# Equivariant graph message passing followed by a mixture-of-experts feed-forward layer

A Trainium2 kernel in raw Bass, and a series of changes to it. Each change is traced through the code, then its result is given.

The kernel sorts 41250 edges into 20 buckets and 344 tiles: the vector and scalar engines fill rings of one-hot rows (`tile_oh`, `slot_oh`), and PE multiplies 323 columns of them into `ps_inv`. Beside that it builds a node table in `tab_sb`, which SP stores to `table_d`. The main loop gathers records and source rows by indirect DMA from Pool, forms edge weights on PE over banks seeded from `c_rep`, multiplies them on the vector engine, and adds each tile's sums into `sums`. Large regions are reused: `region_s` holds `x_sb` and `tab_sb` and then `sums`, while `region_r` holds `scan`, then the one-hot rings, then expert weights. Engines run separate programs, and within each Block hand-counted semaphores order the handovers between them.

## The inputs

The reference program's inputs, by name, type and shape:

~~~text
x: float32 [1250, 512]
src: int32 [41250]
dst: int32 [41250]
edge_attr_20: float32 [41250, 20]
edge_attr_3: float32 [41250, 3]
edge_weight: float32 [41250]
L0_gnn_W_in2f_s: float32 [128, 128]
L0_gnn_W_in2f_v: float32 [128, 128]
L0_gnn_Wf1: float32 [20, 128]
L0_gnn_bf1: float32 [128]
L0_gnn_Wf2: float32 [128, 768]
L0_gnn_bf2: float32 [768]
L0_gnn_W1_s: float32 [256, 128]
L0_gnn_W1_v: float32 [256, 128]
L0_gnn_W2_s: float32 [128, 128]
L0_gnn_W2_v: float32 [128, 128]
L0_ffn_Wg: float32 [512, 8]
L0_ffn_W1: float32 [8, 512, 1024]
L0_ffn_b1: float32 [8, 1024]
L0_ffn_W2: float32 [8, 1024, 512]
L0_ffn_b2: float32 [8, 512]
~~~

## The kernel

This version passes the check below. Parts that the changes do not touch are left out, as marked.

~~~python
import math
from contextlib import ExitStack
import numpy as np
import concourse.bass as bass
from concourse import mybir
from concourse.alu_op_type import AluOpType as ALU
F32 = mybir.dt.float32
I32 = mybir.dt.int32
BF16 = mybir.dt.bfloat16
F16 = mybir.dt.float16
ACT = mybir.ActivationFunctionType
AX = mybir.AxisListType
P = 128
NODES, HID, FDIM, EDGES, RBF = 1250, 512, 128, 41250, 20
BLOCKS = 10
BP = NODES // BLOCKS
BUCKETS = 20
WIDE = 64
NCOLS = -(-EDGES // P)
PADDED = NCOLS * P
TAIL = -(-(PADDED - EDGES) // P)
PLANES = 5
QUAD = 4
TILES = -(-((EDGES + BUCKETS * (P - 1)) // P) // QUAD) * QUAD
QUADS = TILES // QUAD
TCOLS = -(-TILES // P)
OH_RING = 16
BESIDE = 12
POSITIVE = -(-NCOLS // 2)
LEAST = 46
FRACTION = 7
SIGN = 256
FAR = 4
def column(n):
    return n // 2 + POSITIVE * (n % 2)
RING = 3
GRING = 6
PRING = 4
SRING = 2
BODIES = QUADS // RING
REC = 32
PARTS = 4
R_W, R_VEC, R_LOCAL, R_DST = 20, 21, 24, 25
MAGIC = 12582912.0
INVALID = 64.0
EPS = 1e-5
LOG2 = math.log(2.0)
Y0 = 1.0 / math.sqrt(4.0 * math.pi)
Y1 = math.sqrt(3.0 / (4.0 * math.pi))
EXPERTS, FFN = 8, 1024
CAP = max(NODES * 2 // EXPERTS, 1)
RCH = 3
RP = CAP // RCH
HK, FK = HID // P, FFN // P
SEARCH, UNROLL = 15, 5
TOK = 6
W_A, W_Q, W_D, W_B = range(4)
P_A, P_D, P_Q, P_B, PRODS = 0, 1, 4, 5, 8
SUM_A, SUM_D0, SUM_C0, SUM_B = 0, 1, 4, 7
SUMS = 8 * BP
class Chain:
    def __init__(self, eng, sem, n=0):
        self.eng, self.sem, self.n = eng, sem, n
    def add(self, ins):
        self.n += 1
        ins.then_inc(self.sem, 1)
    def wait(self):
        self.eng.wait_ge(self.sem, self.n)
    def __call__(self, ins):
        self.add(ins)
        self.wait()
def hold(eng, semaphore, value, passed):
    eng.wait_ge(semaphore, value)
    eng.sem_inc(passed, 1)
def build(nc, x, src, rec_in, w_s, w_v, wf1, bf1, wf2, bf2, w1s, w1v, w2s, w2v,
          wg, wu, bu, wd, bd, out):
    ctx = ExitStack()
    with ctx:
        def sb(name, shape, dtype=F32):
            return ctx.enter_context(nc.sbuf_tensor(name, shape, dtype))
        def sem(name):
            return ctx.enter_context(nc.semaphore(name))
        table_d = nc.dram_tensor("table_d", [NODES, HID], F32, kind="Internal").ap()
        rec_d = nc.dram_tensor("rec_d", [1 + PADDED, REC], F32, kind="Internal").ap()
        xn_d = nc.dram_tensor("xn_d", [NODES, HID], F32, kind="Internal").ap()
        region_u = sb("region_u", [P, NCOLS * REC])
        region_r = sb("region_r", [P, 2 * HK * FFN])
        region_s = sb("region_s", [P, 2 * BLOCKS * HID])
        region_x = sb("region_x", [P, BLOCKS * HID])
        unsorted = region_u[:, :].rearrange("p (j r) -> p j r", r=REC)
        x_sb = region_s[:, 0:BLOCKS * HID].rearrange("p (t h) -> p t h", t=BLOCKS)
        tab_sb = region_s[:, BLOCKS * HID:2 * BLOCKS * HID].rearrange("p (t h) -> p t h", t=BLOCKS)
        sums = region_s[:, 0:BUCKETS * HID]
        sums_t = region_u[:, 0:BLOCKS * SUMS]
        x1 = region_x[0:BP, :].rearrange("p (t h) -> p t h", t=BLOCKS)
        def by_bucket(flat):
            return flat.rearrange("p (b j) -> p b j", b=BUCKETS)
        masks = region_x[:, 0:BUCKETS * NCOLS // 2].bitcast(BF16)
        at_planes = BUCKETS * NCOLS // 2
        planes = region_x[:, at_planes:at_planes + PLANES * NCOLS].rearrange("p (k j) -> p k j", k=PLANES)
        squares = region_x[:, 0:4 * NCOLS].rearrange("p (k j) -> p k j", k=4)
        target, local, bucket, bad, place = (planes[:, k, :] for k in range(PLANES))
        scan = region_r[:, 0:BUCKETS * NCOLS]
        at_slots = OH_RING * TILES // 2
        at_far = at_slots + OH_RING * P // 2
        tile_oh = region_r[:, 0:at_slots].bitcast(BF16).rearrange("p (g t) -> p g t", g=OH_RING)
        slot_oh = region_r[:, at_slots:at_far].bitcast(BF16).rearrange("p (g s) -> p g s", g=OH_RING)
        far = region_r[:, at_far:at_far + FAR * P // 2].bitcast(BF16).rearrange("p (g s) -> p g s", g=FAR)
        gath = sb("gath", [P, GRING, HID])
        prod = sb("prod", [P, PRING, PRODS, FDIM])
        oneh = sb("oneh", [P, PRING, 4, WIDE])
# ... lines 112 to 114 left out
        soft = sb("soft", [P, 2, QUAD * P])
        c_rep = sb("c_rep", [P, 4 * FDIM])
        h_flat = h_t[:, :, :].rearrange("p a b -> p (a b)")
        src_i = soft[:, 0, 0:NCOLS].bitcast(I32)
# ... lines 119 to 122 left out
        cnt, before, total, off, ends, tiles, upto, base, row_at = (
            h_flat[:, k * BUCKETS:(k + 1) * BUCKETS] for k in range(9))
        at_map = 9 * BUCKETS
        bucket_le = h_flat[:, at_map:at_map + TCOLS * BUCKETS].rearrange("p (k b) -> p k b", k=TCOLS)
        ident = sb("ident", [P, P])
        lower = sb("lower", [P, P])
# ... lines 129 to 154 left out
        PS = ctx.enter_context(nc.psum_tensor("PS", [P, 8, 512], F32))
        ps_w = [PS[:, bank, :] for bank in (2, 3, 5, 6)]
        ps_h = PS[:, 4, :]
        ps_t = PS[:, 7, 0:P]
        ps_c = PS[:, 5, 0:2 * BUCKETS]
        ps_inv = PS[:, 1, 0:TILES]
        ps_d = PS[:, 7, :]
# ... lines 162 to 168 left out
        pe_passed = sem("pe_passed")
        s_null = sem("s_null")
        s_vec = sem("s_vec")
        s_recd = sem("s_recd")
# ... lines 173 to 179 left out
        s_tabe = sem("s_tabe")
        s_table = sem("s_table")
        s_wready = sem("s_wready")
        s_cps = sem("s_cps")
# ... lines 184 to 192 left out
        s_mapped = sem("s_mapped")
        s_zero = sem("s_zero")
        recs_in = [sem(f"recs_in{r}") for r in range(RING)]
        rows_in = [sem(f"rows_in{g}") for g in range(GRING)]
# ... lines 197 to 258 left out
        GROUP = 4
        xn_t = [at[:, 0:HK * GROUP * BP].rearrange("p (k n) -> p k n", k=HK) for at in (prod_f, gath_f[:, 2 * 4 * BP:])]
        logits_t = region_s[0:EXPERTS, BLOCKS * HID:BLOCKS * HID + NODES]
        bu_raw = sb("bu_raw", [EXPERTS * FK, P])
        bu_col = sb("bu_col", [P, EXPERTS * FK])
        xn = region_s[0:BP, 0:BLOCKS * HID].rearrange("p (t h) -> p t h", t=BLOCKS)
        up_w = [r[:, 0:HK * FFN].rearrange("p (k f) -> p k f", k=HK) for r in (region_u, region_r)]
        dn_w = [r[:, HK * FFN:2 * HK * FFN].rearrange("p (k h) -> p k h", k=FK) for r in (region_u, region_r)]
# ... lines 267 to 269 left out
        rank_oh = region_s[0:BP, at_oh:at_oh + BLOCKS * CAP // 2].bitcast(BF16).rearrange("p (t r) -> p t r", t=BLOCKS)
        ex_rows = region_x[0:RP, 0:2 * RCH * HID].rearrange("p (a c h) -> p a c h", a=2, c=RCH)
        bd_sb = region_x[0:RP, 2 * RCH * HID:2 * RCH * HID + 2 * HID].rearrange("p (a h) -> p a h", a=2)
        y_sb = gath_f[0:RP, :].rearrange("p (a c h) -> p a c h", a=2, c=RCH)
        GE = BLOCKS * EXPERTS
# ... lines 275 to 293 left out
        def load_up(sp, e, slot, part):
            k = HK // PARTS
            rows = wu[bass.ds(e, 1), part * k * P:(part + 1) * k * P, :].rearrange("a (k p) f -> p (a k) f", p=P)
            sp.dma_start(up_w[slot][:, part * k:(part + 1) * k, :], rows).then_inc(w_up[slot], 16)
        def load_down(sp, e, slot, part):
            k = FK // PARTS
            rows = wd[bass.ds(e, 1), part * k * P:(part + 1) * k * P, :].rearrange("a (k p) h -> p (a k) h", p=P)
            sp.dma_start(dn_w[slot][:, part * k:(part + 1) * k, :], rows).then_inc(w_dn[slot], 16)
        with nc.Block() as block:
            @block.sync
            def _(sp):
                sp.dma_start(src_i, src).then_inc(s_src, 16)
                sp.dma_start(unsorted, rec_in).then_inc(s_edges, 16)
                sp.dma_start(x_sb[0:BP], x.rearrange("(p t) h -> p t h", t=BLOCKS)).then_inc(s_x, 16)
                sp.wait_ge(s_wready, 1)
                for to, of in ((w_in[:, 0, :], w_s), (w_in[:, 1, :], w_v),
                               *((wf1_sb[k * REC:k * REC + RBF, k, :], wf1) for k in range(QUAD)),
                               (wf2_raw, wf2[:, 0:4 * FDIM]),
                               (bf2_raw, bf2.rearrange("(a n) -> a n", a=1)[:, 0:4 * FDIM].to_broadcast(
                                   [96, 4 * FDIM])),
                               (b1col[:, 0:1], bf1.rearrange("(p a) -> p a", a=1)),
                               (w1_sb[:, 0], w1s.rearrange("(f k) c -> f k c", k=2)),
                               (w1_sb[:, 1], w1v.rearrange("(f k) c -> f k c", k=2)),
                               (w2_sb[:, 0, :], w2s), (w2_sb[:, 1, :], w2v),
                               (wg_sb[:, :, :], wg.rearrange("(k p) e -> p k e", p=P))):
                    sp.dma_start(to, of).then_inc(s_small, 16)
                sp.wait_ge(s_null, 1)
                sp.dma_start(rec_d[0:1, :], null[0:1, :]).then_inc(s_recd, 16)
                sp.wait_ge(s_vec, 1)
                sp.dma_start(rec_d[1:1 + PADDED].rearrange("(p j) r -> p j r", p=P), unsorted).then_inc(s_recd, 16)
                for t in range(0, BLOCKS, 2):
                    sp.wait_ge(s_tabe, t + 2)
                    sp.dma_start(table_d.rearrange("(p t) h -> p t h", t=BLOCKS)[:, t:t + 2, :],
                                 tab_sb[0:BP, t:t + 2, :]).then_inc(s_table, 16)
                sp.dma_start(bu_raw[:, :], bu.rearrange("e (k f) -> (e k) f", f=P)).then_inc(s_bu, 16)
                for t in range(0, BLOCKS, 2):
                    sp.wait_ge(prod_ready, 8 * QUAD + 2 * QUAD * t)
                    sp.dma_start(x1[:, t:t + 2, :], x.rearrange("(p t) h -> p t h", t=BLOCKS)[:, t:t + 2, :]
                                 ).then_inc(s_x1, 16)
                for part in range(2 * PARTS):
                    sp.wait_ge(prod_ready, (32 + 3 * part) * QUAD)
                    (load_up, load_down)[part // PARTS](sp, 1, 1, part % PARTS)
            @block.gpsimd
            def _(pool):
                link = Chain(pool, s_pool)
                nc.gpsimd.iota(iota_i[:, :], pattern=[[1, TILES]], base=0, channel_multiplier=0).then_inc(s_const, 1)
                for at, n, base_ in ((0, POSITIVE, LEAST), (POSITIVE, NCOLS - POSITIVE, SIGN + LEAST),
                                     (NCOLS, POSITIVE, SIGN + LEAST)):
                    nc.gpsimd.iota(name_i[:, at:at + n], pattern=[[1 << FRACTION, n]], base=base_ << FRACTION,
                                   channel_multiplier=1).then_inc(s_const, 1)
                nc.gpsimd.iota(tile_i[:, :], pattern=[[P, TCOLS]], base=0, channel_multiplier=1).then_inc(s_const, 1)
                link(nc.gpsimd.memset(lower[:, :], 1.0))
                nc.gpsimd.affine_select(out=lower[:, :], in_=lower[:, :], compare_op=ALU.is_gt, fill=0.0,
                                        base=0, pattern=[[1, P]], channel_multiplier=-1).then_inc(s_const, 1)
                nc.gpsimd.memset(ones[:, :], 1.0).then_inc(s_const, 1)
                nc.gpsimd.memset(null[:, :], 0.0).then_inc(s_null, 1)
                link(nc.gpsimd.memset(ident[:, :], 0.0))
                nc.gpsimd.affine_select(out=ident[:, :], in_=ident[:, :], compare_op=ALU.not_equal, fill=1.0,
                                        base=0, pattern=[[-1, P]], channel_multiplier=1).then_inc(s_const, 1)
                pool.wait_ge(s_table, 16 * (BLOCKS // 2))
                nc.gpsimd.memset(sums, 0.0).then_inc(s_zero, 1)
                def gather_record(t):
                    q, k = t // QUAD, t % QUAD
                    if q >= RING:
                        hold(pool, prod_ready, t - RING * QUAD + 1, pool_passed)
                        pool.wait_ge(ohy_ready, t - RING * QUAD + 1)
                    nc.gpsimd.indirect_dma_start(
                        out=recs[:, q % RING, k, :], out_offset=None, in_=rec_d,
                        in_offset=bass.IndirectOffsetOnAxis(ap=inv_i[:, t:t + 1], axis=0),
                        bounds_check=PADDED, oob_is_err=False).then_inc(recs_in[q % RING], 16)
                def gather_source(t):
                    q, k = t // QUAD, t % QUAD
                    if k == 0:
                        hold(pool, recs_in[q % RING], 16 * QUAD * (q // RING + 1), pool_passed)
                    if t >= GRING:
                        hold(pool, prod_ready, t - GRING + 1, pool_passed)
                    nc.gpsimd.indirect_dma_start(
                        out=gath[:, t % GRING, :], out_offset=None, in_=table_d,
                        in_offset=bass.IndirectOffsetOnAxis(
                            ap=recs[:, q % RING, k, R_DST:R_DST + 1].bitcast(I32), axis=0),
                        bounds_check=NODES - 1, oob_is_err=False).then_inc(rows_in[t % GRING], 16)
                pool.wait_ge(s_recd, 32)
                hold(pool, i_ready, 1, pool_passed)
                pool.wait_ge(s_wready, 2)
                for t in range(GRING):
                    gather_record(t)
                for t in range(TILES):
                    if t + GRING < TILES:
# ... lines 382 to 384 left out
            def _(act):
                def evacuate_x(t):
                    act.wait_ge(s_xt, t + 1)
                    nc.scalar.copy(prod[:, t % 2, 0:4, 0:BP],
                                   PS[:, 2 + t % 2, 0:4 * BP].rearrange("p (k n) -> p k n", k=4)).then_inc(s_xte, 1)
                def evacuate_table(t):
                    act.wait_ge(s_tab, t + 1)
                    nc.scalar.copy(tab_sb[0:BP, t, :], PS[0:BP, 6 + t % 2, :]).then_inc(s_tabe, 1)
# ... lines 393 to 400 left out
                def slot_one_hot(m):
                    n = 2 * m
                    j = column(n)
                    act.wait_ge(i_far, m + 1)
                    if n >= OH_RING:
                        act.wait_ge(i_done, n - OH_RING + 1)
                    nc.scalar.activation(slot_oh[:, n % OH_RING, :], far[:, m % FAR, :], ACT.Relu, bias=name[:, j:j + 1],
                                         scale=minus_name[:, j:j + 1]).then_inc(i_slot, 1)
                def slot_columns(first, last):
                    turns = range(first // 2, -(-last // 2))
                    for m in turns:
                        distance(m)
                        if m > turns[0]:
                            slot_one_hot(m - 1)
                    slot_one_hot(turns[-1])
                act.wait_ge(s_sq, 1)
                nc.scalar.activation(squares[:, 0, :], squares[:, 3, :], ACT.Sqrt).then_inc(s_rt, 1)
                act.wait_ge(s_sq, 2)
                nc.scalar.activation(rstd[0:BP, 1, :], rstd[0:BP, 0, :], ACT.Sqrt).then_inc(s_rt, 1)
                evacuate_x(0)
                evacuate_x(1)
                for t in range(BLOCKS):
                    evacuate_table(t)
                    if t + 2 < BLOCKS:
                        evacuate_x(t + 2)
                    slot_columns(BESIDE * t, BESIDE * (t + 1))
                slot_columns(BESIDE * BLOCKS, NCOLS)
                nc.scalar.preload_act_table_set("natural_log_exp_and_others")
                act.wait_ge(s_wready, 2)
                act.sem_inc(rec_t_ready, 1)
                act.wait_ge(s_cps, 3)
                nc.scalar.copy(c_rep[:, :], ps_d).then_inc(s_cps, 1)
                def evacuate_records(q, r):
                    act.wait_ge(t_done, q + 1)
                    nc.scalar.copy(rec_t[:, r, :], ps_t).then_inc(rec_t_ready, 1)
                def size_of_z(q):
                    act.wait_ge(m1_done, q + 1)
                    nc.scalar.activation(soft[:, 0, :], ps_h, ACT.Abs, bias=b1col[:, 0:1]).then_inc(soft_chain, 1)
                def exp_of_z(q):
                    act.wait_ge(soft_chain, 2 * q + 1)
                    nc.scalar.activation(soft[:, 0, :], soft[:, 0, :], ACT.Exp, scale=-1.0).then_inc(soft_chain, 1)
                def log_of_z(q, first=False):
                    act.wait_ge(soft_chain, 2 * q + 2)
                    if not first:
                        act.wait_ge(h_ready, q)
                    nc.scalar.activation(soft[:, 1, :], soft[:, 0, :], ACT.Ln, bias=1.0).then_inc(ln_ready, 1)
                def scaled_one_hots(t, r, k, slot):
                    act.wait_ge(oh_ready, t + 1)
                    for i in range(3):
                        last = nc.scalar.activation(oneh[:, slot, 1 + i, :], oneh[:, slot, 0, :], ACT.Copy,
                                                    scale=recs[:, r, k, R_VEC + i:R_VEC + i + 1])
                    last.then_inc(ohy_ready, 1)
                def seed(t, slot):
                    act.wait_ge(prod_ready, t - PRING + 1)
                    nc.scalar.copy(ps_w[slot], c_rep[:, :]).then_inc(seeded, 1)
                def step(q, r, ahead=True):
                    nxt, t = (r + 1) % RING, QUAD * q + QUAD
                    if not ahead:
                        return
# ... lines 460 to 483 left out
            def _(dve):
                link = Chain(dve, s_v)
                def newton_rsqrt(out_, v, root, tmp):
                    link(nc.vector.reciprocal(out_, root))
                    link(nc.vector.tensor_tensor(tmp, out_, out_, ALU.mult))
                    link(nc.vector.tensor_tensor(tmp, tmp, v, ALU.mult))
                    link(nc.vector.tensor_scalar(tmp, tmp, -0.5, 1.5, ALU.mult, ALU.add))
                    link(nc.vector.tensor_tensor(out_, out_, tmp, ALU.mult))
                def rounded(out_, in_, scale, shift):
                    link(nc.vector.tensor_scalar(out_, in_, scale, shift, ALU.mult, ALU.add))
                    link(nc.vector.tensor_scalar(out_, out_, MAGIC, None, ALU.add))
                    link(nc.vector.tensor_scalar(out_, out_, MAGIC, None, ALU.subtract))
                tail = slice(NCOLS - TAIL, NCOLS)
                def count_edges():
                    link(nc.vector.tensor_copy(target, src_i))
                    rounded(local, target, 1.0 / BUCKETS, -0.475)
                    link(nc.vector.scalar_tensor_tensor(out=bucket, in0=local, scalar=-float(BUCKETS), in1=target,
                                                        op0=ALU.mult, op1=ALU.add))
                    link(nc.vector.tensor_scalar(bad[:, tail], target[:, tail], NODES - 0.5, INVALID, ALU.is_ge, ALU.mult))
                    link(nc.vector.tensor_tensor(bucket[:, tail], bucket[:, tail], bad[:, tail], ALU.add))
                    for b in range(BUCKETS):
                        link.add(nc.vector.tensor_scalar(by_bucket(masks)[:, b, :], bucket, float(b), None, ALU.is_equal))
                    link.wait()
                    link(nc.vector.tensor_tensor_scan(scan, masks, masks, 0.0, ALU.add, ALU.bypass))
                    link(nc.vector.tensor_copy(ends, by_bucket(scan)[:, :, NCOLS - 1]))
                    link.add(nc.vector.tensor_copy(cnt[:, 0:1], ends[:, 0:1]))
                    link.add(nc.vector.tensor_tensor(cnt[:, 1:], ends[:, 1:], ends[:, :-1], ALU.subtract))
                    link.wait()
                    dve.sem_inc(s_tot, 1)
                def place_buckets():
                    dve.wait_ge(s_base, 1)
                    link(nc.vector.tensor_copy(h_flat[:, BUCKETS:3 * BUCKETS], ps_c))
                    rounded(tiles, total, 1.0 / P, 0.498)
                    link(nc.vector.tensor_tensor_scan(upto, tiles, tiles, 0.0, ALU.add, ALU.bypass))
# ... lines 518 to 522 left out
                def place_edges():
                    at = by_bucket(scan)
                    for b in range(BUCKETS):
                        link.add(nc.vector.scalar_tensor_tensor(out=at[:, b, :], in0=at[:, b, :], scalar=off[:, b:b + 1],
                                                                in1=by_bucket(masks)[:, b, :], op0=ALU.add, op1=ALU.mult))
                    link.wait()
                    for to, of in ((slice(0, 10), slice(10, 20)), (slice(0, 5), slice(5, 10)),
# ... lines 530 to 534 left out
                def split_places():
                    tile, slot = target, bucket
                    rounded(tile, place, 1.0 / P, -0.498)
                    link(nc.vector.scalar_tensor_tensor(out=slot, in0=tile, scalar=-float(P), in1=place,
                                                        op0=ALU.mult, op1=ALU.add))
                    dve.sem_inc(i_name, 1)
# ... lines 541 to 548 left out
                def directions():
                    dve.wait_ge(s_rt, 1)
                    vec = unsorted[:, :, R_VEC:R_VEC + 3]
                    newton_rsqrt(squares[:, 1, :], squares[:, 3, :], squares[:, 0, :], squares[:, 2, :])
                    link(nc.vector.tensor_tensor(vec, vec, squares[:, 1, :].unsqueeze(2).to_broadcast([P, NCOLS, 3]),
                                                 ALU.mult))
                    dve.sem_inc(s_vec, 1)
                def map_tiles():
                    link(nc.vector.tensor_copy(tile_f[:, 0], tile_i[:, :]))
                    link(nc.vector.tensor_tensor(bucket_le, tile_f[:, 0].unsqueeze(2).to_broadcast([P, TCOLS, BUCKETS]),
                                                 upto.unsqueeze(1).to_broadcast([P, TCOLS, BUCKETS]), ALU.is_ge))
                    link(nc.vector.tensor_reduce(tile_f[:, 1], bucket_le, AX.X, ALU.add))
                    link(nc.vector.tensor_scalar(tile_f[:, 1], tile_f[:, 1], BUCKETS - 1.0, float(HID), ALU.min, ALU.mult))
                    dve.sem_inc(s_map, 1)
                def column_one_hots(n):
                    slot, j = n % OH_RING, column(n)
                    if n >= OH_RING:
                        dve.wait_ge(i_done, n - OH_RING + 1)
                    last = nc.vector.tensor_scalar(tile_oh[:, slot, :], iota_h[:, 0:TILES], target[:, j:j + 1], None,
                                                   ALU.is_equal)
# ... lines 569 to 572 left out
                def read_names():
                    part, at = parts[0].bitcast(I32), parts[1].bitcast(I32)
                    bits = ps_inv.bitcast(I32)
                    link(nc.vector.tensor_scalar(part, bits, 23 - FRACTION, (1 << FRACTION) - 1, ALU.logical_shift_right,
                                                 ALU.bitwise_and))
                    link(nc.vector.tensor_scalar(at, bits, 23, None, ALU.logical_shift_right))
                    link(nc.vector.scalar_tensor_tensor(out=parts[0], in0=part, scalar=float(NCOLS), in1=at,
                                                        op0=ALU.mult, op1=ALU.add))
                    link(nc.vector.tensor_scalar(parts[1], at, float(SIGN), float(POSITIVE - SIGN), ALU.is_ge, ALU.mult))
                    link(nc.vector.tensor_tensor(parts[0], parts[0], parts[1], ALU.add))
                    link(nc.vector.tensor_scalar(inv_i[:, :], parts[0], 1.0 - LEAST, 0.0, ALU.add, ALU.max))
# ... lines 584 to 611 left out
                def by_parts(out_, raw):
                    for to, at, f in ((W_A, 0, Y0), (W_Q, half, Y1), (W_B, 1, Y1 / math.sqrt(3.0)), (W_D, half + 1, Y0)):
                        link(nc.vector.tensor_scalar(out_[:, to, :], raw[:, at:at + half - 1:2], f, None, ALU.mult))
                by_parts(wf2_sb, wf2_raw)
                by_parts(crow, bf2_raw)
                link(nc.vector.tensor_scalar(b1col[:, 1:2], b1col[:, 0:1], -1.0, None, ALU.mult))
                link(nc.vector.tensor_scalar(b1col[:, 2:3], b1col[:, 0:1], LOG2, None, ALU.subtract))
                link(nc.vector.tensor_scalar(b1rep[:, :], ones[:, 0:96], b1col[:, 2:3], None, ALU.mult))
                link(nc.vector.tensor_scalar(w2_sb[:, 0, :], w2_sb[:, 0, :], 1.0 / math.sqrt(FDIM), None, ALU.mult))
                link(nc.vector.tensor_scalar(w2_sb[:, 1, :], w2_sb[:, 1, :],
                                             1.0 / math.sqrt(FDIM * 2 * FDIM), None, ALU.mult))
                link(nc.vector.memset(c_sb[:, :], 0.0))
                link(nc.vector.memset(ones_c[:, :], 1.0))
                dve.sem_inc(s_cps, 1)
                dve.wait_ge(s_cps, 2)
                link(nc.vector.tensor_tensor(crow, crow, ps_d[0:96, :].rearrange("p (k f) -> p k f", k=4), ALU.add))
                for n in range(3):
                    link(nc.vector.tensor_copy(cpart, crow))
                    link(nc.vector.tensor_copy(c_sb[32 * n:32 * n + 1, :],
                                               cpart[32 * n:32 * n + 1].rearrange("p k f -> p (k f)")))
                    link(nc.vector.tensor_tensor(crow, crow, cpart, ALU.subtract))
                dve.sem_inc(s_wready, 1)
                for j in range(NCOLS):
                    column_one_hots(j)
                dve.wait_ge(s_mapped, 1)
                link(nc.vector.tensor_copy(map_i[:, :], PS[0:1, 4, 0:TCOLS * P]))
                dve.wait_ge(i_done, NCOLS)
                read_names()
                dve.sem_inc(i_ready, 1)
                dve.wait_ge(s_zero, 1)
                def hidden(q, r):
                    dve.wait_ge(ln_ready, q + 1)
                    nc.vector.scalar_tensor_tensor(out=h_t[:, r, :], in0=ps_h, scalar=b1col[:, 1:2],
                                                   in1=soft[:, 1, :], op0=ALU.max, op1=ALU.add).then_inc(h_ready, 1)
                def one_hot(t, r, k, slot, body, first=False):
                    rec = recs[:, r, k, :]
                    dve.wait_ge(recs_in[r], 16 * QUAD * body + 16 * QUAD)
                    if not first:
                        dve.wait_ge(s_done, 2 * t - 2 * PRING + 2)
                    nc.vector.tensor_scalar(oneh[:, slot, 0, :], iota_f[:, :], rec[:, R_LOCAL:R_LOCAL + 1],
                                            rec[:, R_W:R_W + 1], ALU.is_equal, ALU.mult).then_inc(oh_ready, 1)
                def products(t, r, k, slot, body):
                    g, turn = (QUAD * r + k) % GRING, (QUAD * r + k) // GRING
                    s, v = gath[:, g, 0:FDIM], gath[:, g, FDIM:].rearrange("p (i f) -> p i f", i=3)
                    w = ps_w[slot].rearrange("p (k f) -> p k f", k=4)
                    dve.wait_ge(rows_in[g], body * 32 + 16 * turn + 16)
                    dve.wait_ge(w_ready, t + 1)
                    nc.vector.tensor_tensor(prod[:, slot, P_A:P_Q + 1:P_Q - P_A, :], w[:, W_A:W_Q + 1, :],
                                            s.unsqueeze(1).to_broadcast([P, 2, FDIM]), ALU.mult)
                    nc.vector.tensor_tensor(prod[:, slot, P_D:P_D + 3, :],
                                            w[:, W_D:W_D + 1, :].to_broadcast([P, 3, FDIM]), v, ALU.mult)
                    nc.vector.tensor_tensor(prod[:, slot, P_B:P_B + 3, :],
                                            w[:, W_B:W_B + 1, :].to_broadcast([P, 3, FDIM]), v, ALU.mult
                                            ).then_inc(prod_ready, 1)
                def flush(t, bank, first=False):
                    at = dve.value_load(map_i[0:1, bass.ds(t, 1)], min_val=0, max_val=(BUCKETS - 1) * HID)
                    dve.wait_ge(s_done, 2 * t + 2)
                    if not first:
                        dve.wait_ge(flushed, t)
                    block = sums[:, bass.ds(at, HID)]
                    nc.vector.tensor_tensor(block, block, PS[:, bank, :], ALU.add).then_inc(flushed, 1)
                def step(q, r, body, ahead=True):
# ... lines 674 to 694 left out
            def _(pe):
                pe.wait_ge(s_const, 8)
                pe.wait_ge(s_tot, 1)
                nc.tensor.matmul(ps_c[:, 0:BUCKETS], lower[:, :], cnt, start=True, stop=True)
                nc.tensor.matmul(ps_c[:, BUCKETS:2 * BUCKETS], ones[:, :], cnt, start=False, stop=True,
                                 skip_group_check=True).then_inc(s_base, 1)
                def transpose_x(t):
# ... lines 702 to 704 left out
                    for k in range(4):
                        cols = x_sb[0:BP, t, 0:FDIM] if k == 0 else x_sb[0:BP, t, FDIM + k - 1:HID:3]
                        last = nc.tensor.transpose(PS[:, 2 + t % 2, k * BP:(k + 1) * BP], cols, ident[0:BP, 0:BP])
                    last.then_inc(s_xt, 1)
# ... lines 709 to 717 left out
                def add_column(n):
                    slot = n % OH_RING
                    pe.wait_ge(i_oh, n + 1)
                    if n % 2 == 0:
                        pe.wait_ge(i_slot, n // 2 + 1)
                    nc.tensor.matmul(ps_inv, slot_oh[:, slot, :], tile_oh[:, slot, :], start=n == 0, stop=n == NCOLS - 1
                                     ).then_inc(i_done, 1)
# ... lines 725 to 748 left out
                def transpose_records(q, r, body):
                    pe.wait_ge(recs_in[r], 16 * QUAD * body + 16 * QUAD)
                    hold(pe, rec_t_ready, q + 1, pe_passed)
                    nc.tensor.transpose(ps_t, recs[:, r].rearrange("p k c -> p (k c)"), ident[:, :]).then_inc(t_done, 1)
                def first_layer(q, r):
                    pe.wait_ge(rec_t_ready, q + 2)
                    for k in range(QUAD):
                        last = nc.tensor.matmul(ps_h[:, k * P:(k + 1) * P], wf1_sb[:, k, :], rec_t[:, r, :],
                                                start=k == 0, stop=k == QUAD - 1, skip_group_check=True)
                    last.then_inc(m1_done, 1)
                def second_layer(q, r, k, slot):
                    pe.wait_ge(h_ready, q + 1)
                    pe.wait_ge(seeded, QUAD * q + k + 1)
                    nc.tensor.matmul(ps_w[slot], h_t[:, r, k * P:(k + 1) * P],
                                     wf2_sb[:, :, :].rearrange("p k f -> p (k f)"),
                                     start=False, stop=True, skip_group_check=True).then_inc(w_ready, 1)
# ... lines 765 to 769 left out
                    def plain(half):
                        return nc.tensor.matmul(
                            PS[0:WIDE, bank, half * 2 * FDIM:(half + 1) * 2 * FDIM], oneh[:, slot, 0, :],
                            prod[:, slot, 2 * half:2 * half + 2, :].rearrange("p k f -> p (k f)"),
                            start=half == 0, stop=half == 1, skip_group_check=True)
                    def scaled(i):
                        to = PS[WIDE:P, bank, :].rearrange("p (k f) -> p k f", k=4)[:, i:4:3 - i, :]
                        return nc.tensor.matmul(to, oneh[:, slot, 1 + i, :],
                                                prod[:, slot, P_Q:P_B + i + 1:1 + i, :],
                                                start=i == 0, stop=i == 2, skip_group_check=True)
# ... lines 780 to 803 left out
        def take_sums(copy, b, bank):
            n = -(-(NODES - b) // BUCKETS)
            at = b % BLOCKS * SUMS
            to = sums_t[:, at:at + SUMS].rearrange("p (g k n) -> p g k n", g=2, k=4)[:, :, :, b // BLOCKS:b // BLOCKS + 2 * n - 1:2]
            return copy(to, PS[:, bank, :].rearrange("p (k g n) -> p g k n", k=4, g=2)[:, :, :, 0:n])
        with nc.Block() as block:
            @block.sync
            def _(sp):
# ... lines 812 to 818 left out
                sp.dma_start(xn_d.rearrange("(p t) h -> p t h", t=BLOCKS), xn).then_inc(s_xnd, 16)
            @block.gpsimd
            def _(pool):
                nc.gpsimd.iota(tok_i[:, 0, :], pattern=[[0, BLOCKS]], base=0, channel_multiplier=1).then_inc(g_tok, 1)
                nc.gpsimd.iota(tok_i[:, 1, :], pattern=[[1, BLOCKS]], base=0, channel_multiplier=0).then_inc(g_tok, 1)
            @block.scalar
            def _(act):
# ... lines 826 to 839 left out
                def even_sums(t):
                    act.wait_ge(n_t, 2 * t + 1)
                    take_sums(nc.scalar.copy, t, (0, 6)[t % 2]).then_inc(n_fa, 1)
# ... lines 843 to 863 left out
            def pos_col(e, t):
                return pos[:, :, :].rearrange("p e t -> p (e t)")[:, bass.ds(e * BLOCKS + t, 1)]
            @block.vector
            def _(dve):
# ... lines 868 to 876 left out
                def residual(t):
                    dve.wait_ge(n_c, t + 1)
                    r = PS[0:BP, 4 + t % 2, :]
                    nc.vector.tensor_tensor(x1[:, t, 0:FDIM], x1[:, t, 0:FDIM], r[:, 0:FDIM], ALU.add)
                    v = x1[:, t, FDIM:HID].rearrange("p (d i) -> p i d", i=3)
                    nc.vector.tensor_tensor(v, v, r[:, FDIM:HID].rearrange("p (i d) -> p i d", i=3),
                                            ALU.add).then_inc(n_x1, 1)
                    dve.wait_ge(n_x1, t + 1)
                    link(nc.vector.bn_stats(st[0:BP, t, 0:6], x1[:, t, :]))
                    link(nc.vector.bn_aggr(mv[0:BP, t, :], st[0:BP, t, 0:6]))
                def odd_sums(t):
                    dve.wait_ge(n_t, 2 * t + 2)
                    take_sums(nc.vector.tensor_copy, t + BLOCKS, (1, 7)[t % 2]).then_inc(n_fd, 1)
# ... lines 890 to 915 left out
                link(nc.vector.tensor_copy(rsel[:, :].rearrange("k (t e) -> k t e", e=EXPERTS),
                                           ident[0:EXPERTS, 0:EXPERTS].unsqueeze(1).to_broadcast(
                                               [EXPERTS, BLOCKS, EXPERTS])))
                dve.sem_inc(g_pr, 1)
# ... lines 920 to 925 left out
                link(nc.vector.tensor_reduce(red[:, 0, :], logits, AX.X, ALU.max))
                link(nc.vector.tensor_tensor(probs[:, :, :], logits, red[:, 0, :].unsqueeze(2).to_broadcast(
                    [BP, BLOCKS, EXPERTS]), ALU.subtract))
                dve.sem_inc(n_z, 1)
                dve.wait_ge(n_ez, 1)
                link(nc.vector.tensor_reduce(red[:, 0, :], probs[:, :, :], AX.X, ALU.add))
                link(nc.vector.reciprocal(red[:, 1, :], red[:, 0, :]))
                link(nc.vector.tensor_tensor(probs[:, :, :], probs[:, :, :], red[:, 1, :].unsqueeze(2).to_broadcast(
                    [BP, BLOCKS, EXPERTS]), ALU.mult))
                dve.sem_inc(g_pr, 1)
# ... lines 936 to 939 left out
                for k in range(2):
                    link(nc.vector.tensor_copy(tok[:, :, :, k], tok_i[:, k, :].unsqueeze(1).to_broadcast(
                        [BP, EXPERTS, BLOCKS])))
                link(nc.vector.tensor_copy(rest[:, :, :], probs[:, :, :].rearrange("p t e -> p e t")))
# ... lines 944 to 951 left out
                def search_step(i):
                    nc.vector.tensor_tensor(cand[:, 0, :], thr[:, :].to_broadcast([GE, 4]), adds,
                                            ALU.bitwise_or).then_inc(b_ch, 1)
                    dve.wait_ge(b_ch, 3 * i + 1)
# ... lines 956 to 994 left out
            def _(pe):
                def transpose_sums(t):
                    for b, bank, free in ((t, (0, 6)[t % 2], n_fa), (t + BLOCKS, (1, 7)[t % 2], n_fd)):
                        if t >= 2:
                            pe.wait_ge(free, t - 1)
                        for k in range(4):
                            at = b * HID + k * P
                            last = nc.tensor.transpose(PS[:, bank, k * P:(k + 1) * P], sums[:, at:at + P], ident[:, :])
                        last.then_inc(n_t, 1)
                def first_weights(t):
# ... lines 1005 to 1045 left out
                def logits_of(g):
                    n = len(groups[g]) * BP
                    pe.wait_ge(n_xte, groups[g][-1] + 1)
                    for k in range(HK):
                        last = nc.tensor.matmul(PS[0:EXPERTS, 4 + g, 0:n], wg_sb[:, k, :], xn_t[g % 2][:, k, 0:n],
                                                start=k == 0, stop=k == HK - 1)
                    last.then_inc(n_lg, 1)
# ... lines 1053 to 1084 left out
        with nc.Block() as block:
            @block.sync
            def _(sp):
                def biases(e, slot):
                    sp.dma_start(bd_sb[:, slot, :], bd[bass.ds(e, 1), :].to_broadcast([RP, HID])).then_inc(w_bd[slot], 16)
                sp.wait_ge(s_out0, 16)
                for slot in range(2):
                    biases(slot, slot)
                with sp.Fori(0, EXPERTS // 2 - 1) as i:
                    for slot in range(2):
# ... lines 1095 to 1101 left out
                        biases(e + 2, slot)
            @block.gpsimd
            def _(pool):
                pool.wait_ge(s_out0, 16)
# ... lines 1106 to 1115 left out
                def add_rows(e, slot):
                    for c in range(RCH):
                        hold(pool, f_y, RCH * e + c + 1 + 6, pool_passed)
                        nc.gpsimd.indirect_dma_start(
                            out=out, out_offset=bass.IndirectOffsetOnAxis(ap=idx_add[:, slot, c:c + 1], axis=0),
                            in_=y_sb[:, slot, c, :], in_offset=None, compute_op=ALU.add).then_inc(f_add, 16)
                def settle(e):
                    pool.wait_ge(f_add, 16 * RCH * e + 16 * RCH)
                    pool.sem_inc(f_free, 1)
# ... lines 1125 to 1160 left out
                def rank_one_hots(e):
                    for t in range(BLOCKS):
                        rank = pos[:, :, :].rearrange("p e t -> p (e t)")[:, bass.ds(e * BLOCKS + t, 1)]
                        last = nc.vector.tensor_scalar(rank_oh[:, t, :], iota_h[0:BP, 0:CAP], rank, None, ALU.is_equal)
                    last.then_inc(l_oh, 1)
                def take_list(e, slot):
                    dve.wait_ge(l_ps, e + 1)
                    got = PS[0:RP, 2, 0:RCH * TOK].rearrange("p (c k) -> p c k", k=TOK)
                    nc.vector.tensor_copy(ex_list[:, slot, :, :], got).then_inc(l_took, 1)
                    dve.wait_ge(l_took, e + 1)
                    nc.vector.scalar_tensor_tensor(out=idx_e[:, slot, :], in0=ex_list[:, slot, :, 0], scalar=float(BLOCKS),
                                                   in1=ex_list[:, slot, :, 1], op0=ALU.mult, op1=ALU.add).then_inc(l_idx, 1)
# ... lines 1173 to 1180 left out
                def transposed(e, slot):
                    for k in range(HK):
                        dve.wait_ge(f_tx, HK * e + k + 1 + 8)
                        nc.vector.tensor_copy(ex_t[:, slot, k, :], PS[:, 6 + k % 2, 0:CAP]).then_inc(f_txe, 1)
# ... lines 1185 to 1251 left out
                def expert(e, slot, body, ahead):
                    if ahead is not None:
                        list_of(e + 1)
                    layer_one(e, slot, body, ahead)
                    layer_two(e, slot, body)
# ... lines 1257 to 1264 left out
def kernel(x, src, dst, edge_attr_20, edge_attr_3, edge_weight, L0_gnn_W_in2f_s, L0_gnn_W_in2f_v,
# ... lines 1266 to 1286 left out
    aps = {name: nc.dram_tensor(name, a.shape, mybir.dt.from_np(a.dtype), kind="ExternalInput").ap()
           for name, a in inputs.items()}
    out = nc.dram_tensor("out", [NODES, HID], F32, kind="ExternalOutput").ap()
# ... lines 1290 to 1293 left out
~~~

## The check

Each version is built for the chip and then run in the instruction-level simulator with its race detector on. The run must end, and the outputs must be finite and agree with the reference within bounds. A version can fail by a data race (a PSUM bank conflict among them), a semaphore race, a deadlock, NaN or inf, wrong values, a read of memory that it has not written, or a refusal by the build. The simulator fills memory that was never written with NaN and refuses most reads of bytes that still belong to an earlier tile.

## Change 1, to the kernel above

~~~diff
--- before.py
+++ after.py
@@ -24,7 +24,7 @@
 TILES = -(-((EDGES + BUCKETS * (P - 1)) // P) // QUAD) * QUAD
 QUADS = TILES // QUAD
 TCOLS = -(-TILES // P)
-OH_RING = 16
+OH_RING = 32
 BESIDE = 12
 POSITIVE = -(-NCOLS // 2)
 LEAST = 46
@@ -325,6 +325,9 @@
                     sp.wait_ge(s_tabe, t + 2)
                     sp.dma_start(table_d.rearrange("(p t) h -> p t h", t=BLOCKS)[:, t:t + 2, :],
                                  tab_sb[0:BP, t:t + 2, :]).then_inc(s_table, 16)
+                sp.wait_ge(s_null, 2)
+                sp.wait_ge(s_table, 16 * (BLOCKS // 2))
+                sp.dma_start(by_bucket(sums), c_rep[:, :].unsqueeze(1).to_broadcast([P, BUCKETS, HID])).then_inc(s_zero, 16)
                 sp.dma_start(bu_raw[:, :], bu.rearrange("e (k f) -> (e k) f", f=P)).then_inc(s_bu, 16)
                 for t in range(0, BLOCKS, 2):
                     sp.wait_ge(prod_ready, 8 * QUAD + 2 * QUAD * t)
@@ -347,11 +350,11 @@
                                         base=0, pattern=[[1, P]], channel_multiplier=-1).then_inc(s_const, 1)
                 nc.gpsimd.memset(ones[:, :], 1.0).then_inc(s_const, 1)
                 nc.gpsimd.memset(null[:, :], 0.0).then_inc(s_null, 1)
+                nc.gpsimd.memset(c_rep[:, :], 0.0).then_inc(s_null, 1)
                 link(nc.gpsimd.memset(ident[:, :], 0.0))
                 nc.gpsimd.affine_select(out=ident[:, :], in_=ident[:, :], compare_op=ALU.not_equal, fill=1.0,
                                         base=0, pattern=[[-1, P]], channel_multiplier=1).then_inc(s_const, 1)
                 pool.wait_ge(s_table, 16 * (BLOCKS // 2))
-                nc.gpsimd.memset(sums, 0.0).then_inc(s_zero, 1)
                 def gather_record(t):
                     q, k = t // QUAD, t % QUAD
                     if q >= RING:
@@ -429,6 +432,7 @@
                 act.wait_ge(s_wready, 2)
                 act.sem_inc(rec_t_ready, 1)
                 act.wait_ge(s_cps, 3)
+                act.wait_ge(s_zero, 16)
                 nc.scalar.copy(c_rep[:, :], ps_d).then_inc(s_cps, 1)
                 def evacuate_records(q, r):
                     act.wait_ge(t_done, q + 1)
@@ -638,7 +642,7 @@
                 dve.wait_ge(i_done, NCOLS)
                 read_names()
                 dve.sem_inc(i_ready, 1)
-                dve.wait_ge(s_zero, 1)
+                dve.wait_ge(s_zero, 16)
                 def hidden(q, r):
                     dve.wait_ge(ln_ready, q + 1)
                     nc.vector.scalar_tensor_tensor(out=h_t[:, r, :], in0=ps_h, scalar=b1col[:, 1:2],
~~~

The change doubles `OH_RING` to 32 and zeroes `sums` by a broadcast DMA from a Pool-zeroed `c_rep` instead of by a Pool memset. Two things are to be checked: whether `c_rep` holds its zeros from the memset until the DMA has read them, ahead of the scalar copy of `ps_d`, and whether the enlarged `tile_oh`, `slot_oh` and `far` fit in `region_r` without touching live data.

`nc.gpsimd.memset(c_rep[:, :], 0.0)` gives `s_null` its second increment, so `sp.wait_ge(s_null, 2)` passes only with both memsets complete. SP also waits for `s_table` at 80, the sum of all five table stores, so `tab_sb` has been read out. The DMA then repeats the 512 columns of `c_rep` 20 times over the 10240 of `sums`, and it alone raises `s_zero`. The copy of `ps_d` stands behind `act.wait_ge(s_zero, 16)`. The ten `evacuate_table` calls that SP needs precede that wait in the scalar program, so no circle forms and the zeros hold.

`region_r` has 8192 columns. `tile_oh` now takes 0 to 5503, `slot_oh` runs to 7551 and `far` to 7807; `scan` covers 0 to 6459. The part of `scan` newly covered belongs to buckets 12 to 19, which `place_edges` consumes in its first fold, `slice(10, 20)`, before it finishes the lower buckets that the rings already overlay. Expert weights arrive only from `prod_ready` 128, and `products` follow `dve.wait_ge(i_done, NCOLS)`. No live data is touched.

Verdict: it passes the check.

Result: the version passed the check.

## Change 2, to the kernel above

~~~diff
--- before.py
+++ after.py
@@ -24,7 +24,7 @@
 TILES = -(-((EDGES + BUCKETS * (P - 1)) // P) // QUAD) * QUAD
 QUADS = TILES // QUAD
 TCOLS = -(-TILES // P)
-OH_RING = 16
+OH_RING = 32
 BESIDE = 12
 POSITIVE = -(-NCOLS // 2)
 LEAST = 46
@@ -347,6 +347,7 @@
                                         base=0, pattern=[[1, P]], channel_multiplier=-1).then_inc(s_const, 1)
                 nc.gpsimd.memset(ones[:, :], 1.0).then_inc(s_const, 1)
                 nc.gpsimd.memset(null[:, :], 0.0).then_inc(s_null, 1)
+                nc.gpsimd.memset(c_rep[:, :], 0.0).then_inc(s_null, 1)
                 link(nc.gpsimd.memset(ident[:, :], 0.0))
                 nc.gpsimd.affine_select(out=ident[:, :], in_=ident[:, :], compare_op=ALU.not_equal, fill=1.0,
                                         base=0, pattern=[[-1, P]], channel_multiplier=1).then_inc(s_const, 1)
~~~

The change doubles `OH_RING` to 32 and adds a Pool memset of `c_rep` that increments `s_null`. Two things are to be checked: whether the memset of `c_rep` is ordered before the scalar copy of `ps_d` into `c_rep`, and whether `tile_oh`, `slot_oh` and `far`, at their new offsets in `region_r`, stay inside it and clear of data still in use.

The memset of `c_rep` stands on Pool ahead of the `ident` pair, whose `affine_select` gives `s_const` its eighth increment, after one for `iota_i`, three for `name_i` and one each for `tile_i`, `lower` and `ones`. The Trainium skill's GPSIMD Engine Reference says that a core starts an instruction after finishing its share of the one before, and that an instruction completes when all eight cores have. So `s_const` at 8 means that `c_rep` is written. PE passes `pe.wait_ge(s_const, 8)` before any transpose raises `s_xt`, and `evacuate_x(0)` waits for `s_xt` ahead of the `ps_d` copy. The copy follows the memset. By the same core order, `s_null` at 1 still means `null`.

`tile_oh` takes 32 * 344 / 2 = 5504 columns, `slot_oh` 2048 and `far` 256: 7808 of 8192. `slot_oh` now overlays buckets 17 to 19 of `scan`, consumed in the first fold, no later than buckets 8 to 11 where it lay. `tile_oh` grows over buckets 8 to 17, which the vector engine folds before it fills `tile_oh` itself. `far` lies past `scan`. Expert weights wait for `prod_ready` 128, reached only after all 323 columns.

Verdict: it passes the check.

Result: the version passed the check.

## Change 3, on top of change 1

~~~diff
--- before.py
+++ after.py
@@ -24,7 +24,7 @@
 TILES = -(-((EDGES + BUCKETS * (P - 1)) // P) // QUAD) * QUAD
 QUADS = TILES // QUAD
 TCOLS = -(-TILES // P)
-OH_RING = 32
+OH_RING = 16
 BESIDE = 12
 POSITIVE = -(-NCOLS // 2)
 LEAST = 46
~~~

The change sets `OH_RING` from 32 back to 16, keeping the DMA that zeroes `sums` from `c_rep`. Two things are to be checked: whether the `i_done` waits in `slot_one_hot` and `column_one_hots` protect each of the sixteen slots until `add_column` has read it, and whether the scalar engine, held by those waits, still reaches every `evacuate_table` that the zeroing DMA's `s_table` wait depends on.

With sixteen slots, column n uses slot n % 16, and from n = 16 on both `slot_one_hot` and `column_one_hots` wait for `i_done` at n - 15. The Trainium skill's page TensorE: Matmul & The Clock Gate states that matmuls complete in program order, so that count means `add_column(n - 16)` has read the slot. Column 16 waits for 1, the matmul of column 0. The three buffers end at column 4031 of 8192.

Turn t of the scalar loop fills even columns 12t to 12t + 10, so its deepest wait is `i_done` at 12t - 5, for column 12t - 6. The scalar engine served every even column below 12t in earlier turns, so it never waits for one it has yet to fill. `column_one_hots` also looks sixteen back, and `add_column` asks for `i_oh` and `i_slot`; none of them waits for `s_zero`, and the kernel above already runs them with sixteen slots. The scalar and vector waits on `s_zero` stand after all their column work. The ten evacuations bring `s_tabe` to 10, five stores bring `s_table` to 80, and the DMA raises `s_zero` to 16.

Verdict: it passes the check.

Result: the version passed the check.
